# A change to a kernel

A Trainium2 kernel in raw Bass. Each change is traced through the code before it is run; then its result is given, and at the end why.

## The inputs

From the reference program:

~~~python
kernel_name = 'mk_seq_preln_d1_jaxref_r8_daf3a8'
~~~

The reference program's inputs, by name, type and shape:

~~~text
L0_attn_x: float32 [1, 2048, 256]
L0_attn_global_tokens: float32 [1, 16, 256]
L0_attn_ln_scale: float32 [256]
L0_attn_ln_bias: float32 [256]
L0_attn_Wq: float32 [256, 256]
L0_attn_Wk: float32 [256, 256]
L0_attn_Wv: float32 [256, 256]
L0_attn_Wo: float32 [256, 256]
L0_ffn_gate_w: float32 [64, 256]
L0_ffn_w_gate: float32 [64, 176, 256]
L0_ffn_w_up: float32 [64, 176, 256]
L0_ffn_w_down: float32 [64, 256, 176]
L0_ffn_sh_gate: float32 [352, 256]
L0_ffn_sh_up: float32 [352, 256]
L0_ffn_sh_down: float32 [256, 352]
~~~

## The kernel

This version passes the check below. Parts that the changes do not touch are left out, as marked.

~~~python
from contextlib import ExitStack
import concourse.bass as bass
from concourse import mybir
F32 = mybir.dt.float32
BF16 = mybir.dt.bfloat16
I32 = mybir.dt.int32
U32 = mybir.dt.uint32
ALU = mybir.AluOpType
ACT = mybir.ActivationFunctionType
AX = mybir.AxisListType
P = 128
T, D = 2048, 256
NT = T // P
DC = D // P
H, HD, G, WIN = 16, 16, 16, 32
BLK = 64
NB = P // BLK
WK = WIN + BLK
NK = WK + G
RG = 4
NJ = H // RG
HV = HD + 1
EX, TOPK, F, FS = 64, 6, 176, 352
CAP = 2 * ((T * TOPK + EX - 1) // EX)
MAIN = 256
TPE = CAP // P
FT = F - P
W1C = 2 * P + 64 + FT
META = D
ROW = 272
ZW = 2176
ZN = EX * P * ROW // (P * ZW)
LN_EPS = 1e-5
SM_SCALE = float(HD) ** -0.5
NEG = -1e30
BIG = 1 << 15
UN = 4
FC = 3
NL = 6
NTL = 2
NPAIR = (NT - NL - NTL) // 2
NTP = NTL // 2
# ... lines 43 to 48 stand in the diff
        self.off, self.i, self.coef = off, i, coef
    def __add__(self, n):
        return Step(self.off + n, self.i, self.coef)
    def __sub__(self, n):
        return self + -n
    def times(self, per, n=0):
        const = per * self.off + n
        return const if self.i is None else self.i * (per * self.coef) + const
    def turn(self, per, n=0, ring=UN):
        const = per * (self.off // ring) + n
        return const if self.i is None else self.i * (per * self.coef // ring) + const
    @property
    def slot(self):
        return self.off % UN
    @property
    def odd(self):
        return self.off % 2
    def first(self, n=1):
        return self.i is None and self.off < n
def build(nc, x, glob, ln_s, ln_b, wq, wk, wv, wo, gate, w1, w2, shg, shu, shd, out):
    rows = nc.dram_tensor("expert_rows", (EX * CAP, ROW), F32, kind="Internal").ap()
    acc_a = nc.dram_tensor("acc_a", (T + CAP, D), F32, kind="Internal").ap()
    acc_b = nc.dram_tensor("acc_b", (T + CAP, D), F32, kind="Internal").ap()
    with ExitStack() as ctx:
        def sb(name, shape, dt=F32):
            return ctx.enter_context(nc.sbuf_tensor(name, shape, dt))
        def sem(name):
            return ctx.enter_context(nc.semaphore(name))
        def sem2(name, n=2):
            return [sem(f"{name}{j}") for j in range(n)]
        PS = ctx.enter_context(nc.psum_tensor("PS", [P, 8, 512], F32))
        passed = sem("passed")
        def hold(e, sm, value):
            e.wait_ge(sm, value)
            if not isinstance(value, int):
                e.sem_inc(passed, 1)
        ident = sb("ident", [P, P])
        tri = sb("tri", [P, P], BF16)
        ones = sb("ones", [P, P], BF16)
# ... lines 88 to 93 left out
        gT = sb("gT", [P, DC, G])
        wq_s, wk_s, wv_s, wo_s = (sb(n, [P, DC, D]) for n in ("wq_s", "wk_s", "wv_s", "wo_s"))
        gate_s = sb("gate_s", [P, DC, EX])
        shg_s = sb("shg_s", [P, DC, FSP])
        shu_s = sb("shu_s", [P, DC, FSP])
        shd_s = sb("shd_s", [P, 3, D])
        XN = sb("XN", [P, 2, D])
# ... lines 101 to 106 left out
        scale1 = sb("scale1", [P, NT])
        shift1 = sb("shift1", [P, NT])
# ... lines 109 to 117 left out
        KW = sb("KW", [P, 2, DC, NB, NK])
        VS = sb("VS", [P, UN, H, HV])
        VW = sb("VW", [P, UN, NB, H, HV])
        SMX = sb("SMX", [P, NT * D])
        SM = SMX[:, 0:2 * H * NK].rearrange("p (t h k) -> p t h k", t=2, h=H)
        XA = SMX[:, :].rearrange("p (t d) -> p t d", t=NT)
# ... lines 124 to 128 left out
        X1 = sb("X1", [P, NT, D])
        XR = sb("XR", [P, UN, ROW])
# ... lines 131 to 144 left out
        Macc = sb("Macc", [P, EX], BF16)
# ... lines 146 to 148 left out
        slot = sb("slot", [P, UN, TOPK], I32)
# ... lines 150 to 158 left out
        W2 = sb("W2", [P, UN, 2, D])
        XG = sb("XG", [P, UN, 2, ROW])
        XET = sb("XET", [P, 2, DC, MAIN])
        hit = sb("hit", [P, 2, TOPK])
        wsel = sb("wsel", [P, UN, 2])
        lost = sb("lost", [P, 2])
        dest = sb("dest", [P, UN, 2], I32)
        SL = sb("SL", [P, 2, 2, MAIN])
        HE = sb("HE", [P, 2, 2, MAIN])
        YE = sb("YE", [P, UN, 2, D])
        zero = sb("zero", [P, ZW])
        XB = sb("XB", [P, NT, D])
        gkv_loaded, wq_loaded = sem("gkv_loaded"), sem("wq_loaded")
        ln_loaded, wog_loaded = sem("ln_loaded"), sem("wog_loaded")
        w2_clear = sem("w2_clear")
        ident_ready, mask_ready = sem("ident_ready"), sem("mask_ready")
        sh_loaded = sem("sh_loaded")
# ... lines 176 to 182 stand in the diff
        stat1, var1_ready, xn_ready = sem("stat1"), sem("var1_ready"), sem("xn_ready")
        xt_done, xt_evac = sem("xt_done"), sem("xt_evac")
        aot_done, aot_evac = sem("aot_done"), sem("aot_evac")
        qk_done, qk_evac = sem("qk_done"), sem("qk_evac")
        vo_done, v_evac, x1_ready = sem("vo_done"), sem("v_evac"), sem("x1_ready")
        vw_loaded = sem2("vw_loaded", UN)
        s_done, s_read = sem("s_done"), sem("s_read")
# ... lines 190 to 212 left out
        dve_e = sem("dve_e")
        et_done, et_evac = sem("et_done"), sem("et_evac")
        gu_done, gt_done = sem("gu_done"), sem("gt_done")
# ... lines 216 to 222 stand in the diff
        S_ps = PS[:, 0:4, 0:NJ * NK].rearrange("p g (j k) -> p g j k", j=NJ)
        SM_v = SM[:, :, :, :].rearrange("p t (g j) k -> p t g j k", g=RG)
        PT_ps = PS[0:NK, 0:4, :].rearrange("p g (j q) -> p g j q", j=NJ)
        AOT_ps = PS[:, 4, 0:D].rearrange("p (c q) -> p c q", c=DC)
        XT_ps = PS[:, 4, D:2 * D].rearrange("p (c q) -> p c q", c=DC)
        O_ps = PS[:, 4, 0:H * HV].rearrange("p (h v) -> p h v", h=H)
        X2T_ps = PS[:, 5, 0:D].rearrange("p (c q) -> p c q", c=DC)
        gate_ps = PS[:, 5, D:D + EX]
        pos_ps = PS[:, 5, D + EX:D + 2 * EX]
        cnt_ps = PS[:, 5, D + 2 * EX:D + 3 * EX]
        down_ps = PS[:, 6, 0:D]
        V_ps = PS[:, 6, 0:D]
        WO_ps = PS[:, 6, D:2 * D]
        last_pos_ps = PS[:, 6, 0:EX]
        u_ps = PS[:, 6, 0:FSP].rearrange("p (f t) -> p f t", f=FC)
        Q_ps = PS[:, 7, 0:D].rearrange("p (c q) -> p c q", c=DC)
        K_ps = PS[:, 7, D:2 * D].rearrange("p (c q) -> p c q", c=DC)
        g_ps = PS[:, 7, 0:FSP].rearrange("p (f t) -> p f t", f=FC)
        LB, LP, LC, LD, LE, LF = 1, 2, 3, 4, 5, 6
# ... lines 242 to 244 left out
        def live(b):
            return 0 <= b < NT
# ... lines 247 to 251 left out
        def pair_ps(first, h):
            n = (2 - h) * 2 * P
            return PS[:, first + h, 0:n].rearrange("p (f t) -> p f t", t=2 * P)
        def vw_all(b):
            return 48 * (b // UN + 1) - (16 if b % UN == 0 else 0)
        def in_flight(engine, step):
            for j in range(UN):
                step(Step(j))
            with engine.Fori(0, EX // UN - 2) as i:
                for j in range(UN):
                    step(Step(UN + j, i, UN))
            for j in range(UN):
# ... lines 264 to 269 stand in the diff
        block = ctx.enter_context(nc.Block())
        def zero_piece(engine, t, k):
            dst = rows.rearrange("(e t p) r -> t e (p r)", t=TPE, p=P)[t].rearrange("e (h w) -> e h w", h=2)
            return engine.dma_start(dst[:, :, k * ZW:(k + 1) * ZW], zero[:, :])
        @block.sync
        def _(sp):
            def piece(q):
                t, n = PIECES[q]
                sp.dma_start(X1[:, t:t + n, :], x[t * P:(t + n) * P, :].rearrange("(t p) d -> p t d", p=P))\
                  .then_inc(x_loaded[q], 16)
            piece(0)
            sp.dma_start(lns[:, 0, :], ln_s).then_inc(ln_loaded, 16)
            sp.dma_start(lns[:, 1, :], ln_b).then_inc(ln_loaded, 16)
            for q in range(1, len(PIECES)):
                piece(q)
            chunk = "(c p) n -> p c n"
            for dst, src in ((wo_s, wo), (gate_s, gate)):
                sp.dma_start(dst[:, :, :], src.rearrange(chunk, p=P)).then_inc(wog_loaded, 16)
            sp.dma_start(shg_s[:, :, 0:FS], shg.rearrange(chunk, p=P)).then_inc(sh_loaded, 16)
            sp.dma_start(shu_s[:, :, 0:FS], shu.rearrange(chunk, p=P)).then_inc(sh_loaded, 16)
            sp.dma_start(shd_s[:, 0:2, :], shd[0:2 * P, :].rearrange(chunk, p=P)).then_inc(sh_loaded, 16)
            sp.dma_start(shd_s[0:FS - 2 * P, 2, :], shd[2 * P:FS, :]).then_inc(sh_loaded, 16)
            def weights(e, j):
                sp.dma_start(W1[:, j], w1[bass.ds(e, 1)].rearrange("e p c n -> p (e c) n")).then_inc(ew_loaded[j], 16)
                sp.dma_start(W2[:, j, 0, :], w2[bass.ds(e, 1), 0:P].rearrange("e p n -> p (e n)")).then_inc(ew_loaded[j], 16)
                sp.dma_start(W2[0:FT, j, 1, :], w2[bass.ds(e, 1), P:F].rearrange("e p n -> p (e n)")).then_inc(ew_loaded[j], 16)
# ... lines 296 to 299 left out
            def step(s):
                a = s
                if live(a):
                    sp.wait_ge(v_evac, a + 1)
                    if a >= UN:
                        sp.wait_ge(pv_done, RG * (a - UN + 1))
                    v = a % UN
                    sp.dma_start(VW[WIN:WK, v, 0], VS[0:BLK, a % UN]).then_inc(vw_loaded[v], 16)
                    sp.dma_start(VW[0:WK, v, 1], VS[BLK - WIN:P, a % UN]).then_inc(vw_loaded[v], 16)
                    if a > 0:
                        sp.dma_start(VW[0:WIN, v, 0], VS[P - WIN:P, (a - 1) % UN]).then_inc(vw_loaded[v], 16)
                if s == LF + 2:
                    sp.wait_ge(w2_clear, 1)
# ... lines 313 to 315 left out
            n0 = MAIN // P
            sp.wait_ge(routed, 1)
            for j in range(UN):
                expert_rows(j, j, 0, n0)
            sp.wait_ge(cmax_ready, 1)
            most = sp.value_load(cmax[0:1, 0:1], min_val=0, max_val=T)
            with sp.Fori(0, EX // UN - 1) as i:
                for j in range(UN):
                    hold(sp, et_done, i * UN + (j + 1))
                    hold(sp, idx_ready, i * UN + (j + 1))
                    expert_rows(i * UN + (j + UN), j, 0, n0)
                    hold(sp, dn_done, i * UN + (j + 1))
                    weights(i * UN + (j + UN), j)
            with sp.If(most > MAIN):
                with sp.Fori(0, EX // UN) as i:
                    for j in range(UN):
                        hold(sp, idx_ready, i * UN + (EX - UN + j + 1))
                        hold(sp, dn_done, i * UN + (EX - UN + j + 1))
                        expert_rows(i * UN + j, j, n0, TPE - n0)
                        weights(i * UN + j, j)
# ... lines 336 to 351 stand in the diff
            for q in range(4):
                sp.wait_ge(sum_ready, q + 1)
                sp.dma_start(tokens(out, q), held(X1, q)).then_inc(out_stored, 16)
            sp.wait_ge(out_stored, 16 * 4)
        @block.tensor
# ... lines 357 to 363 stand in the diff
            for c in range(DC):
                for d in range(DC):
# ... lines 366 to 372 stand in the diff
                a, b1, b2, c, d1, d2, e1, e2 = (s - k for k in (0, LB, LP, LC, LD, LE, LE, LF))
                if live(b1):
                    pe.wait_ge(qk_evac, b1 + 1)
                    if b1 == 0:
                        pe.wait_ge(glob_evac, 1)
                    else:
                        pe.wait_ge(s_read, RG * b1)
                    if b1 > 1:
                        pe.wait_ge(pt_evac, RG * (b1 - 1))
                    for half in range(2):
                        for k in range(DC):
                            for w in range(NB):
                                for g in (2 * half, 2 * half + 1):
                                    r = slice(32 * g, 32 * g + 32)
                                    mm = pe.matmul(S_ps[:, g, NB * k + w, :],
                                                   QT[r, b1 % 2, k, w].rearrange("p e q -> p (e q)"),
                                                   KW[r, b1 % 2, k, w, :], start=True, stop=True)
                        mm.then_inc(s_done, 1)
                if live(d1):
# ... lines 392 to 395 left out
                    if d1 > 1:
                        pe.wait_ge(pos_read, d1 - 1)
                    for k in range(DC):
                        mm = pe.transpose(X2T_ps[:, k, :], XR[:, d1 % UN, k * P:(k + 1) * P], ident[:, :])
                    mm.then_inc(x2t_done, 1)
                if live(a):
                    pe.wait_ge(xn_ready, a + 1)
                    if c >= 0:
                        pe.wait_ge(ao_ready, c + 1)
                    if a == 0:
                        pe.wait_ge(ident_ready, 1)
                    else:
                        pe.wait_ge(xt_evac, a)
                    for k in range(DC):
                        mm = pe.transpose(XT_ps[:, k, :], XN[:, a % 2, k * P:(k + 1) * P], ident[:, :])
                    mm.then_inc(xt_done, 1)
                    if a < LP:
                        warm(WARM[1])
                if live(c):
                    pe.wait_ge(ao_ready, c + 1)
                    for k in range(DC):
                        mm = pe.transpose(AOT_ps[:, k, :], AO[:, c % 2, k * P:(k + 1) * P], ident[:, :])
                    mm.then_inc(aot_done, 1)
                if early(e2):
                    pe.wait_ge(sh_mul, e2 + 1)
                    for f in range(FC):
                        mm = pe.matmul(down_ps, SH[:, f, :], shd_s[:, f, :], start=(f == 0), stop=(f == FC - 1))
# ... lines 423 to 434 left out
                def transposes(n):
                    pe.wait_ge(exp_ready, RG * b2 + n + 1)
                    if live(b1):
                        pe.wait_ge(s_read, RG * b1 + n + 1)
                    if b2 > 0:
                        pe.wait_ge(pt_evac, RG * (b2 - 1) + n + 1)
# ... lines 441 to 470 left out
                if live(d2):
# ... lines 472 to 475 left out
                    pe.matmul(pos_ps, ones[:, :], Macc[:, :], start=False, stop=True).then_inc(pos_done, 1)
# ... lines 477 to 494 left out
                if early(e1):
# ... lines 496 to 499 left out
                    for f in range(FC):
                        for k in range(DC):
                            mm = pe.matmul(u_ps[:, f, :], shu_s[:, k, f * P:(f + 1) * P], X2T[:, e1, k, :],
                                           start=(k == 0), stop=(k == DC - 1))
                    mm.then_inc(u_done, 1)
                if live(b2):
                    pe.wait_ge(xt_evac, min(a + 1, NT))
# ... lines 507 to 512 stand in the diff
                            for e in range(2):
                                h = 8 * k + 2 * n + e
                                for q in range(NB):
                                    mm = pe.matmul(O_ps[q * BLK:(q + 1) * BLK, h, :],
                                                   PT[0:NK, n, NB * k + q, e * BLK:(e + 1) * BLK],
                                                   VW[0:NK, b2 % UN, q, h, :], start=True, stop=True)
                        mm.then_inc(pv_done, 1)
            def pair_gate(p):
# ... lines 521 to 527 left out
                for h, fs in pair_halves():
                    for f in range(fs.start, fs.stop):
                        for k in range(DC):
                            mm = pe.matmul(pair_ps(0, h)[:, f - fs.start, :], shg_s[:, k, f * P:(f + 1) * P],
# ... lines 532 to 554 left out
            def placed(d2):
# ... lines 556 to 560 left out
                pe.matmul(last_pos_ps, ones[:, :], Macc[:, :], start=False, stop=True).then_inc(pos_done, 1)
# ... lines 562 to 605 left out
            first, second = ([v] for v in pair_halves())
# ... lines 607 to 635 left out
            for p in range(3, NPAIR):
                pair_gate(p)
                pair_up(p, pair_halves())
                if p == NPAIR - 1:
# ... lines 640 to 642 left out
                    pe.matmul(cnt_ps, ones[:, :], Macc[:, :], start=True, stop=True).then_inc(cnt_done, 1)
# ... lines 644 to 647 left out
            def experts(base, nt):
                n = nt * P
                def rows_t(e):
                    pe.wait_ge(xg_loaded[e.slot], e.turn(16, 16 + base * 16 // UN))
                    if base or not e.first(2):
                        pe.wait_ge(et_evac, e.times(1, base - 1))
                    for t in range(nt):
                        for d in range(DC):
                            mm = pe.transpose(PS[:, e.odd, d * MAIN + t * P:d * MAIN + (t + 1) * P],
                                              XG[:, e.slot, t, d * P:(d + 1) * P], ident[:, :])
                    mm.then_inc(et_done, 1)
                def hidden(e):
                    j, q = e.slot, e.odd
                    pe.wait_ge(ew_loaded[j], e.turn(48, 48 + base * 48 // UN))
                    pe.wait_ge(et_evac, e.times(1, base + 1))
                    if base or not e.first(2):
                        pe.wait_ge(h_ready, e.times(2, 2 * base - 2))
                    for u in range(2):
                        for d in range(DC):
                            mm = pe.matmul(PS[:, 2 + q, u * MAIN:u * MAIN + n], W1[:, j, d, u * P:(u + 1) * P],
                                           XET[:, q, d, 0:n], start=(d == 0), stop=(d == DC - 1))
                    mm.then_inc(gu_done, 1)
                    for d in range(DC):
                        mm = pe.matmul(PS[0:W1C - 2 * P, TAIL[q], 0:n], W1[:, j, d, 2 * P:W1C], XET[:, q, d, 0:n],
                                       start=(d == 0), stop=(d == DC - 1))
                    mm.then_inc(gt_done, 1)
                def down(e):
# ... lines 675 to 681 stand in the diff
                        mm = pe.matmul(PS[:, 5 + q, t * D:(t + 1) * D], HE[:, q, 1, t * P:(t + 1) * P],
                                       W2[:, j, 1, :], start=False, stop=True)
                    mm.then_inc(dn_done, 1)
# ... lines 685 to 696 left out
            experts(0, MAIN // P)
            with pe.If(most > MAIN):
                experts(EX, TPE - MAIN // P)
# ... lines 700 to 709 left out
        def _(act):
            chunk = "(c p) n -> p c n"
            for dst, src in ((gT, glob), (wk_s, wk), (wv_s, wv)):
                act.dma_start(dst[:, :, :], src.rearrange(chunk, p=P)).then_inc(gkv_loaded, 16)
            act.dma_start(wq_s[:, :, :], wq.rearrange(chunk, p=P)).then_inc(wq_loaded, 16)
            act.wait_ge(ident_ready, 1)
# ... lines 716 to 723 stand in the diff
                               bias=shift1[:, a:a + 1], scale=scale1[:, a:a + 1]).then_inc(xn_ready, 1)
            normalise(0)
# ... lines 726 to 736 stand in the diff
                for k in range(NJ):
                    h = NJ * g + k
                    i = act.activation(SM[:, b % 2, h], SM[:, b % 2, h], ACT.Exp, bias=smax[:, b % 2, h:h + 1])
                i.then_inc(exp_ready, 1)
            def pt_copies(b, first):
                for n in (first, first + 1):
# ... lines 743 to 745 left out
                    act.copy(PT[0:NK, n], PT_ps[:, n]).then_inc(pt_evac, 1)
            def step(s):
                a, b1, b2, c, d1, d2, e1 = (s - k for k in (0, LB, LP, LC, LD, LE, LE))
                if s == LF + 1:
                    na = (T + CAP) // P * D // 4
                    act.wait_ge(zero_ready, 1)
                    for acc, done in ((acc_a, a_ready), (acc_b, b_ready)):
                        act.dma_start(acc.rearrange("(p n) d -> p (n d)", p=P).rearrange("p (n w) -> p n w", w=na),
                                     zero[:, 0:na].unsqueeze(1).broadcast_to([P, 4, na])).then_inc(done, 16)
                if live(d1):
                    act.wait_ge(x2t_done, d1 + 1)
                    act.copy(X2T[:, d1], X2T_ps).then_inc(x2t_evac, 1)
                if live(a):
                    act.wait_ge(xt_done, a + 1)
# ... lines 760 to 772 left out
                if live(c):
# ... lines 774 to 776 left out
                    act.copy(AOT[:, c % 2], AOT_ps).then_inc(aot_evac, 1)
# ... lines 778 to 782 left out
                if live(b2):
                    pt_copies(b2, 0)
                if live(b1):
                    exps(b1, 0)
                    exps(b1, 1)
                if live(a):
                    act.wait_ge(vo_done, a + 1)
                    if a >= UN:
                        act.wait_ge(vw_loaded[(a + 1) % UN], vw_all(a + 1 - UN))
                    if live(c):
                        act.wait_ge(x1_ready, c + 1)
# ... lines 794 to 800 stand in the diff
                    if a >= 2:
                        act.wait_ge(s_done, 2 * (a - 1))
                    for e in range(2):
                        act.mul(QT[:, a % 2, :, :, e, :], Q_ps.rearrange("p c (k q) -> p c k q", k=NB), parity[:, e:e + 1])
                    if a == 0:
                        act.copy(KW[:, 0, :, 0, 0:WIN], KW[:, 1, :, 1, WK - WIN:WK])
                    else:
                        act.wait_ge(qk_evac, a)
# ... lines 809 to 814 stand in the diff
                    if live(d2):
                        act.wait_ge(pos_read, d2 + 1)
                    if d1 > 0:
# ... lines 818 to 821 left out
                if live(b1):
                    exps(b1, 2)
                    exps(b1, 3)
# ... lines 825 to 827 left out
            def rows_out(d1):
                act.wait_ge(x2t_done, d1 + 1)
                act.copy(X2T[:, d1], X2T_ps).then_inc(x2t_evac, 1)
            def attended_out(c):
                act.wait_ge(aot_done, c + 1)
                act.wait_ge(vo_done, c + LC - 1)
                act.copy(AOT[:, c % 2], AOT_ps).then_inc(aot_evac, 1)
# ... lines 835 to 862 left out
            most = act.value_load(cmax[0:1, 0:1], min_val=0, max_val=T)
            def experts(base, nt):
                n = nt * P
                def silus(e):
                    q = e.odd
                    act.wait_ge(gu_done, e.times(1, base + 1))
                    if base or not e.first(2):
                        act.wait_ge(h_ready, e.times(2, 2 * base - 2))
                    act.activation(SL[:, q, 0, 0:n], PS[:, 2 + q, 0:n], ACT.Silu).then_inc(silu_ready, 1)
                    act.wait_ge(gt_done, e.times(1, base + 1))
                    act.activation(SL[0:FT, q, 1, 0:n], PS[0:FT, TAIL[q], 0:n], ACT.Silu).then_inc(silu_ready, 1)
                def weighted(e):
                    act.wait_ge(dn_done, e.times(1, base + 1))
                    act.wait_ge(idx_ready, e.times(1, base + 1))
# ... lines 877 to 884 stand in the diff
                    weighted(e)
                silus(Step(0))
                in_flight(act, step)
            experts(0, MAIN // P)
            with act.If(most > MAIN):
                experts(EX, TPE - MAIN // P)
# ... lines 891 to 902 left out
        def _(dve):
            dve.memset(KW[:, :, :, :, :], 0.0)
            dve.memset(VS[:, :, :, HD:HV], 1.0)
            dve.memset(VW[WK:NK, :, :, :, HD:HV], 1.0)
            dve.memset(VW[0:WIN, 0, 0], 1.0)
            dve.wait_ge(ident_ready, 1)
            dve.tensor_reduce(parity[:, :], ident[:, :].rearrange("p (b e d) -> p e b d", e=2, d=HD), AX.XY, ALU.add)\
               .then_inc(dconst, 2)
            class Chain:
                def __init__(self, sem, s, per, base=0):
                    self.sem, self.s, self.per, self.n, self.base = sem, s, per, 0, base
                def __call__(self, ins, held=False):
                    self.n += 1
                    ins.then_inc(self.sem, 1)
                    value = self.s.times(self.per, self.base + self.n)
                    if held:
                        hold(dve, self.sem, value)
                    else:
# ... lines 921 to 945 stand in the diff
            def link(ins):
                linked[0] += 1
                ins.then_inc(dve_l, 1)
                dve.wait_ge(dve_l, linked[0])
            def signal(ins, sm, value):
                ins.then_inc(sm, 1)
# ... lines 952 to 959 stand in the diff
                link(dve.bn_stats(stats3[:, :], x1))
                if c > 0:
                    dve.wait_ge(x2_ready, c)
                link(dve.bn_aggr(mv3[:, :], stats3[:, :]))
                dve.tensor_scalar(veps[:, :], mv3[:, 1:2], LN_EPS, None, ALU.add).then_inc(var_ready, 1)
            def weights(d2):
                wts = XR[:, d2 % UN, META + TOPK:META + 2 * TOPK]
                dve.wait_ge(gexp_ready, d2 + 1)
                link(dve.scalar_tensor_tensor(out=wsum[:, :], in0=gsum[:, :], scalar=1e-20, in1=esum[:, :],
                                              op0=ALU.mult, op1=ALU.add))
                link(dve.reciprocal(winv[:, :], wsum[:, :]))
                dve.tensor_scalar(wts, etop[:, :], winv[:, 0:1], None, ALU.mult).then_inc(wts_ready, 1)
            def marks(d2, ps=pos_ps):
                dve.wait_ge(pos_done, d2 + 1)
                signal(dve.tensor_tensor(hotp[:, :, :], hot[:, d2 % 2],
                                         ps.unsqueeze(1).broadcast_to([P, TOPK, EX]), ALU.mult), pos_read, d2 + 1)
            def choice(d1):
# ... lines 977 to 980 left out
                dve.tensor_scalar(gmax[:, :], top[:, 0:1], -1.0, None, ALU.mult).then_inc(gmax_ready, 1)
# ... lines 982 to 1001 left out
            def rows(c):
# ... lines 1003 to 1006 left out
                dve.tensor_scalar(XR[:, c % UN, 0:D], X1[:, c, :], mv3[:, 0:1], rstd3[:, 0:1],
                                  ALU.subtract, ALU.mult).then_inc(x2_ready, 1)
            def attended(b2):
                dve.wait_ge(pv_done, RG * (b2 + 1))
                if b2 >= 2:
                    dve.wait_ge(aot_done, b2 - 1)
                link(dve.reciprocal(rden[:, :], O_ps[:, :, HD]))
                dve.tensor_tensor(AO[:, b2 % 2, :].rearrange("p (h v) -> p h v", h=H), O_ps[:, :, 0:HD],
                                  rden[:, :].unsqueeze(2).broadcast_to([P, H, HD]), ALU.mult).then_inc(ao_ready, 1)
            def step(s):
                b1, b2, c, d1, d2, e1, e2 = (s - k for k in (LB, LP, LC, LD, LE, LE, LF))
                if live(b1):
# ... lines 1019 to 1023 left out
                    for g in range(RG):
                        if g % 2 == 0:
                            dve.wait_ge(s_done, 2 * b1 + g // 2 + 1)
                        if g == 0 and b1 >= 2:
                            dve.wait_ge(pt_done, RG * (b1 - 1))
                        sm, sp_ = SM_v[:, b1 % 2, g], S_ps[:, g]
                        if b1 == 0:
                            sm, sp_ = split(sm), split(sp_)
                        dve.scalar_tensor_tensor(out=sm, in0=sp_, scalar=SM_SCALE,
                                                 in1=mk,
                                                 op0=ALU.mult, op1=ALU.add).then_inc(s_read, 1)
                if early(e2):
                    dve.wait_ge(shd_done, e2 + 1)
                    dve.scalar_tensor_tensor(out=X1[:, e2, :], in0=down_ps, scalar=res_shift[:, e2:e2 + 1], in1=X1[:, e2, :],
                                             op0=ALU.add, op1=ALU.add).then_inc(sh_add, 1)
                if live(b1):
                    for k in range(2):
                        dve.wait_ge(s_read, RG * b1 + 2 * k + 2)
                        if k == 0 and b1 >= 2:
                            dve.wait_ge(exp_ready, RG * (b1 - 1))
# ... lines 1044 to 1049 stand in the diff
                        dve.wait_ge(sh_mul, e1)
                    dve.scalar_tensor_tensor(out=SG1[:, :, :], in0=TH[:, :, :], scalar=1.0, in1=g_ps,
                                             op0=ALU.add, op1=ALU.mult).then_inc(sg_ready, 1)
# ... lines 1053 to 1065 left out
                if early(e1):
# ... lines 1067 to 1070 left out
                    dve.scalar_tensor_tensor(out=SH[:, :, :], in0=SG1[:, :, :], scalar=0.5, in1=u_ps,
                                             op0=ALU.mult, op1=ALU.mult).then_inc(sh_mul, 1)
                if live(b2):
                    attended(b2)
            def pair_add(p):
                dve.wait_ge(d2_done, p + 1)
                for t in range(2):
                    b = NL + 2 * p + t
                    dve.scalar_tensor_tensor(out=X1[:, b, :], in0=PS[:, 7, t * D:(t + 1) * D],
                                             scalar=res_shift[:, b:b + 1], in1=X1[:, b, :],
                                             op0=ALU.add, op1=ALU.add).then_inc(sh_add, 1)
            def pair_product(p):
                for h, fs in pair_halves():
# ... lines 1084 to 1086 left out
                    dve.scalar_tensor_tensor(out=SG2[:, fs, :], in0=TH2[:, fs, :], scalar=1.0, in1=pair_ps(0, h),
                                             op0=ALU.add, op1=ALU.mult).then_inc(sg2_ready, 1)
            def pair_hidden(p):
                for h, fs in pair_halves():
# ... lines 1091 to 1094 left out
                    dve.scalar_tensor_tensor(out=SH2[:, fs, :], in0=SG2[:, fs, :], scalar=0.5, in1=pair_ps(2, h),
                                             op0=ALU.mult, op1=ALU.mult).then_inc(sh2_ready, 1)
# ... lines 1097 to 1141 left out
            def experts(base, nt, first):
                n = nt * P
                def choices(e):
# ... lines 1145 to 1147 left out
                    if base or not e.first(UN):
                        dve.wait_ge(y_stored[j], e.turn(16 * nt, base // UN * 32))
# ... lines 1150 to 1157 left out
                    dve.scalar_tensor_tensor(out=dest[:, j, 0:nt], in0=lost[:, 0:nt], scalar=-1.0, in1=token,
                                             op0=ALU.add, op1=ALU.add).then_inc(idx_ready, 1)
                    link.end()
                def rows_t(e):
                    dve.wait_ge(et_done, e.times(1, base + 1))
                    if base or not e.first(2):
                        dve.wait_ge(gt_done, e.times(1, base - 1))
                    dve.tensor_copy(XET[:, e.odd, :, 0:n],
                                    PS[:, e.odd, :].rearrange("p (c n) -> p c n", c=DC)[:, :, 0:n]).then_inc(et_evac, 1)
                def products(e):
                    q = e.odd
                    dve.wait_ge(silu_ready, e.times(2, 2 * base + 1))
                    if base or not e.first(2):
                        dve.wait_ge(dn_done, e.times(1, base - 1))
                    dve.tensor_tensor(HE[:, q, 0, 0:n], SL[:, q, 0, 0:n], PS[:, 2 + q, MAIN:MAIN + n], ALU.mult)\
                       .then_inc(h_ready, 1)
                    dve.wait_ge(silu_ready, e.times(2, 2 * base + 2))
# ... lines 1175 to 1194 left out
            def add_a(q):
                x1, xa = (v[:, q * NQ:(q + 1) * NQ, :] for v in (X1, XA))
                dve.wait_ge(a_in[q], 16)
                dve.wait_ge(sh_add, min(NT, (q + 1) * NQ))
                dve.tensor_tensor(x1, x1, xa, ALU.add).then_inc(a_added, 1)
            def add_b(q):
# ... lines 1201 to 1203 left out
                dve.tensor_tensor(x1, x1, xb, ALU.add).then_inc(sum_ready, 1)
            def tail_product(p):
                for h, fs in pair_halves():
# ... lines 1207 to 1210 left out
                    dve.tensor_tensor(SH2[:, fs, :], TH2[:, fs, :], pair_ps(2, h), ALU.mult).then_inc(sh2_ready, 1)
# ... lines 1212 to 1223 left out
        def _(pool):
# ... lines 1225 to 1237 left out
            def norms(first, n):
                r = slice(first, first + n)
                mean, var, p = mv1[:, r, 0], mv1[:, r, 1], power[:, 0:n]
                pool.wait_ge(var1_ready, first + n)
                link(pool.tensor_scalar(vt1[:, r], var, LN_EPS, None, ALU.add))
                pool.tensor_scalar(neg1[:, r], mean, -1.0, None, ALU.mult)
                link(pool.tensor_tensor(rt1[:, r], vt1[:, r], p, ALU.pow))
                link(pool.tensor_tensor(vt1[:, r], var, rt1[:, r], ALU.mult))
                link(pool.tensor_tensor(vt1[:, r], vt1[:, r], rt1[:, r], ALU.mult))
                link(pool.tensor_scalar(vt1[:, r], vt1[:, r], LN_EPS, None, ALU.add))
                link(pool.tensor_tensor(rt2[:, r], vt1[:, r], p, ALU.pow))
                pool.tensor_tensor(res_shift[:, r], neg1[:, r], rt1[:, r], ALU.mult)
                link(pool.tensor_tensor(scale1[:, r], rt1[:, r], rt2[:, r], ALU.mult))
                pool.tensor_scalar(res_scale[:, r], rt1[:, r], 1.0, None, ALU.add)
                pool.tensor_tensor(shift1[:, r], neg1[:, r], scale1[:, r], ALU.mult).then_inc(norm_ready, 1)
            norms(0, 1)
            norms(1, NQ - 1)
# ... lines 1255 to 1258 left out
            for e in range(2):
                mk = mask[e * BLK:(e + 1) * BLK, :, 0:WK]
                link(pool.affine_select(out=mk, in_=mk, compare_op=ALU.is_gt, fill=NEG, base=0,
                                        pattern=[[0, NB], [1, WK]], channel_multiplier=-1))
                link(pool.affine_select(out=mk, in_=mk, compare_op=ALU.is_ge, fill=NEG, base=WIN,
                                        pattern=[[0, NB], [-1, WK]], channel_multiplier=1))
            pool.memset(mask[:, 0, 0:WIN], NEG).then_inc(mask_ready, 1)
            pool.wait_ge(zero_ready, 1)
            pool.wait_ge(wq_loaded, 16)
# ... lines 1268 to 1274 stand in the diff
                c, d1, d2 = s - LC, s - LD, s - LE
                if live(c):
                    pool.wait_ge(var_ready, c + 1)
# ... lines 1278 to 1283 left out
                if live(d1):
                    if d1 >= UN:
                        pool.wait_ge(slot_stored[d1 % UN], 96 * (d1 // UN))
                    pool.tensor_copy(XR[:, d1 % UN, META + 2 * TOPK:META + 2 * TOPK + 1], token1[:, d1:d1 + 1])\
                        .then_inc(token_ready, 1)
                if live(d2):
# ... lines 1290 to 1293 left out
                    pool.tensor_tensor(Macc[:, :], Macc[:, :], M[:, d2 % 2, :], ALU.add).then_inc(macc_ready, 1)
# ... lines 1295 to 1299 left out
                    for k in range(TOPK):
                        pool.indirect_dma_start(rows, bass.IndirectOffsetOnAxis(ap=slot[:, d2 % UN, k:k + 1], axis=0),
                                                XR[:, d2 % UN, :], None, bounds_check=EX * CAP - 1,
# ... lines 1303 to 1306 left out
            pool.sem_inc(routed, 1)
            pool.wait_ge(cmax_ready, 1)
# ... lines 1309 to 1326 stand in the diff
                    hold(pool, y_stored[before.slot], before.turn(16 * n1, 16 * n1 + 16 * n0 * EX // UN))
                added(e, acc_a, n1, EX)
            n0 = MAIN // P
            n1 = TPE - n0
# ... lines 1331 to 1348 stand in the diff
    from concourse import mybir as _mybir
    from concourse.bass_utils import run_bass_kernel_spmd as _run
    a = {k: _np.asarray(v) for k, v in inputs.items()}
    wg = a["L0_ffn_w_gate"].transpose(0, 2, 1)
    wu = a["L0_ffn_w_up"].transpose(0, 2, 1)
    w1 = _np.zeros((EX, D, W1C), wg.dtype)
# ... lines 1355 to 1358 left out
    data = [
        ("x", a["L0_attn_x"].reshape(T, D)), ("glob", a["L0_attn_global_tokens"].reshape(G, D).T),
        ("ln_s", a["L0_attn_ln_scale"].reshape(DC, P).T), ("ln_b", a["L0_attn_ln_bias"].reshape(DC, P).T),
        ("wq", a["L0_attn_Wq"].T), ("wk", a["L0_attn_Wk"].T), ("wv", a["L0_attn_Wv"].T), ("wo", a["L0_attn_Wo"].T),
        ("gate", a["L0_ffn_gate_w"].T),
        ("w1", w1.reshape(EX, DC, P, W1C).transpose(0, 2, 1, 3)),
        ("w2", a["L0_ffn_w_down"].transpose(0, 2, 1)),
        ("shg", a["L0_ffn_sh_gate"].T), ("shu", a["L0_ffn_sh_up"].T), ("shd", a["L0_ffn_sh_down"].T),
# ... lines 1367 to 1377 left out
~~~

## The check

Each version is built for the chip and then run in the instruction-level simulator with its race detector on. The run must end, and the outputs must be finite and agree with the reference within bounds. A version can fail by a data race, a semaphore race, a deadlock, NaN or inf, wrong values, a read of memory that it has not written, or a refusal by the build. The simulator fills memory that was never written with NaN and refuses most reads of bytes that still belong to an earlier tile. The race detector takes semaphore waits and drains, with what follows from them, as order. Queue order serves between TensorE's matmuls and transposes, except in the row-tile case below; on another engine it does not order a compute instruction's write after an earlier compute instruction's read, whatever the distance. It also counts as data races, when nothing orders them, two engines on one PSUM bank and 32-partition quadrant, reads included; two matmuls from different row tiles of one tiling mode into one bank and quadrant; and two Pool instructions in which different Q7 cores both read or both write the same 16 partitions, the cores being counted from each operand's start partition. A wait on an engine's compute instruction covers its earlier compute instructions. Most reads of SBUF or PSUM bytes last written under another tensor's name are refused, padding included.

## Change 1, to the kernel above

~~~diff
--- before.py
+++ after.py
@@ -43,6 +43,8 @@
 NQ = NT // 4
 WARM = (10, 3, 5)
 PIECES = ((0, 1), (1, 3), (4, 4), (8, 4), (12, 4))
+NORMED = (0, 1, NQ, 2 * NQ)
+BY_DVE = range(2, 6)
 FSP = FC * P
 class Step:
     def __init__(self, off, i=None, coef=0):
@@ -176,7 +178,7 @@
         init_done = sem("init_done")
         dconst = sem("dconst")
         zero_ready, tile_zeroed = sem("zero_ready"), sem2("tile_zeroed", TPE)
-        glob_done, glob_evac = sem("glob_done"), sem("glob_evac")
+        glob_done, glob_evac, glob_values = sem("glob_done"), sem("glob_evac"), sem("glob_values")
         x_loaded = sem2("x_loaded", len(PIECES))
         dve_l = sem("dve_l")
         norm_ready = sem("norm_ready")
@@ -216,7 +218,7 @@
         silu_ready, h_ready = sem("silu_ready"), sem("h_ready")
         dn_done, y_ready = sem("dn_done"), sem("y_ready")
         y_stored = sem2("y_stored", UN)
-        a_closed, b_closed = sem("a_closed"), sem("b_closed")
+        b_closed = sem("b_closed")
         a_in, b_in = sem2("a_in", 4), sem2("b_in", 4)
         a_added, sum_ready, out_stored = sem("a_added"), sem("sum_ready"), sem("out_stored")
         cst = sem("cst")
@@ -264,6 +266,10 @@
                 step(Step(EX - UN + j))
         def has(e):
             return e.i is not None or 0 <= e.off < EX
+        def quarter(v, q):
+            return v[0:T, :].rearrange("(p t) d -> p t d", p=P)[:, q * NQ:(q + 1) * NQ, :]
+        def held(v, q):
+            return v[:, q * NQ:(q + 1) * NQ, :]
         TAIL = (4, 7)
         NE = 3
         ctx.enter_context(nc.allow_low_precision(reason="whole numbers up to 16"))
@@ -336,16 +342,9 @@
                 sp.wait_ge(ew_loaded[0], 48)
             with sp.Else():
                 sp.wait_ge(ew_loaded[0], 48)
-            def quarter(v, q):
-                return v[0:T, :].rearrange("(p t) d -> p t d", p=P)[:, q * NQ:(q + 1) * NQ, :]
             def tokens(v, q):
                 n = T // 4
                 return v[q * n:(q + 1) * n, :].rearrange("(t p) d -> p t d", p=P)
-            def held(v, q):
-                return v[:, q * NQ:(q + 1) * NQ, :]
-            sp.wait_ge(a_closed, 1)
-            for q in range(4):
-                sp.dma_start(held(XA, q), quarter(acc_a, q)).then_inc(a_in[q], 16)
             sp.wait_ge(b_closed, 1)
             for q in range(4):
                 sp.dma_start(held(XB, q), quarter(acc_b, q)).then_inc(b_in[q], 16)
@@ -357,7 +356,7 @@
         def _(pe):
             def warm(n):
                 for _ in range(n):
-                    pe.matmul(PS[:, 5, 0:P], ident[:, :], ident[:, :], start=True, stop=True)
+                    pe.matmul(PS[0:WK, 5, 0:P], ident[:, 0:WK], ident[:, :], start=True, stop=True)
             pe.wait_ge(ident_ready, 1)
             warm(WARM[0])
             pe.wait_ge(gkv_loaded, 16 * 3)
@@ -366,7 +365,7 @@
                     pe.matmul(PS[:, 0, c * G:(c + 1) * G], wk_s[:, d, c * P:(c + 1) * P], gT[:, d, :],
                               start=(d == 0), stop=(d == DC - 1))
             for d in range(DC):
-                mm = pe.matmul(PS[WK:NK, 1, 0:D], gT[:, d, :], wv_s[:, d, :], start=(d == 0), stop=(d == DC - 1),
+                mm = pe.matmul(PS[WK:NK, 5, 0:D], gT[:, d, :], wv_s[:, d, :], start=(d == 0), stop=(d == DC - 1),
                                tile_position=(0, WK))
             mm.then_inc(glob_done, 1)
             def step(s):
@@ -507,6 +506,8 @@
                     if live(c):
                         pe.wait_ge(aot_evac, c + 1)
                     pe.wait_ge(vw_loaded[b2 % UN], vw_all(b2))
+                    if b2 == 0:
+                        pe.wait_ge(glob_values, 1)
                     for n in range(RG):
                         pe.wait_ge(pt_evac, RG * b2 + n + 1)
                         for k in range(DC):
@@ -675,7 +676,7 @@
                     j, q = e.slot, e.odd
                     pe.wait_ge(h_ready, e.times(2, 2 * base + 2))
                     if base or not e.first(2):
-                        pe.wait_ge(y_ready, e.times(1, base - 1))
+                        pe.wait_ge(y_ready, e.times(nt, base * (MAIN // P) - nt))
                     for t in range(nt):
                         pe.matmul(PS[:, 5 + q, t * D:(t + 1) * D], HE[:, q, 0, t * P:(t + 1) * P], W2[:, j, 0, :],
                                   start=True, stop=False)
@@ -716,8 +717,8 @@
             act.activation(etop[:, 0:1], power[:, 0:1], ACT.Exp)
             act.wait_ge(dconst, 2)
             def normalise(a):
-                if a in (0, 1, NQ):
-                    act.wait_ge(norm_ready, min(a, 2) + 1)
+                if a in NORMED:
+                    act.wait_ge(norm_ready, NORMED.index(a) + 1)
                 if a >= 2:
                     act.wait_ge(xt_done, a - 1)
                 act.activation(XN[:, a % 2, :], X1[:, a, :], ACT.Identity,
@@ -726,11 +727,9 @@
             def globals_in():
                 act.wait_ge(glob_done, 1)
                 gk = PS[:, 0, 0:DC * G].rearrange("p (c g) -> p c g", c=DC)
-                for t in range(UN):
+                for t in range(2):
                     for k in range(NB):
-                        if t < 2:
-                            act.copy(KW[:, t, :, k, WK:NK], gk)
-                        a = act.copy(VW[WK:NK, t, k, :, 0:HD], PS[WK:NK, 1, 0:D].rearrange("p (h v) -> p h v", h=H))
+                        a = act.copy(KW[:, t, :, k, WK:NK], gk)
                 a.then_inc(glob_evac, 1)
             def exps(b, g):
                 act.wait_ge(max_ready, 2 * b + g // 2 + 1)
@@ -794,7 +793,7 @@
                     act.copy(VS[:, a % UN, :, 0:HD], V_ps.rearrange("p (h v) -> p h v", h=H)).then_inc(v_evac, 1)
                 if live(b2):
                     pt_copies(b2, 2)
-                if live(a + 1):
+                if live(a + 1) and a > 0 and a + 1 not in BY_DVE:
                     normalise(a + 1)
                 if live(a):
                     act.wait_ge(qk_done, a + 1)
@@ -809,6 +808,8 @@
                         act.copy(KW[:, a % 2, :, 0, 0:WIN], KW[:, 1 - a % 2, :, 1, WK - WIN:WK])
                     act.copy(KW[:, a % 2, :, 0, WIN:WK], K_ps[:, :, 0:BLK])
                     act.copy(KW[:, a % 2, :, 1, 0:WK], K_ps[:, :, BLK - WIN:P]).then_inc(qk_evac, 1)
+                if a == 0:
+                    normalise(a + 1)
                 if live(d1):
                     act.wait_ge(gmax_ready, d1 + 1)
                     act.wait_ge(topi_ready, d1 + 1)
@@ -877,8 +878,8 @@
                     if base or not e.first(UN):
                         act.wait_ge(y_stored[e.slot], e.turn(16 * nt, base // UN * 32))
                     for t in range(nt):
-                        i = act.mul(YE[:, e.slot, t, :], PS[:, 5 + e.odd, t * D:(t + 1) * D], wsel[:, e.slot, t:t + 1])
-                    i.then_inc(y_ready, 1)
+                        act.mul(YE[:, e.slot, t, :], PS[:, 5 + e.odd, t * D:(t + 1) * D],
+                                wsel[:, e.slot, t:t + 1]).then_inc(y_ready, 1)
                 def step(e):
                     if has(e + 1):
                         silus(e + 1)
@@ -921,25 +922,33 @@
                         dve.wait_ge(self.sem, value)
                 def end(self):
                     assert self.n == self.per, (self.n, self.per)
-            for q, (first, n) in enumerate(PIECES):
+            def moments(q):
+                first, n = PIECES[q]
                 dve.wait_ge(x_loaded[q], 16)
                 for t in range(first, first + n):
                     dve.bn_stats(stats[:, t, :], X1[:, t, :]).then_inc(stat1, 1)
                 for t in range(first, first + n):
                     dve.wait_ge(stat1, t + 1)
                     dve.bn_aggr(mv1[:, t, :], stats[:, t, :]).then_inc(var1_ready, 1)
-                if q == 0:
-                    dve.memset(zero[:, :], 0.0).then_inc(zero_ready, 1)
-                if q == 1:
-                    dve.memset(Macc[:, :], 0.0)
-                    dve.memset(ones[:, :], 1.0)
-                    dve.memset(XR[:, :, META:ROW], 0.0)
-                    dve.memset(shg_s[:, :, FS:FSP], 0.0)
-                    dve.memset(shu_s[:, :, FS:FSP], 0.0)
-                    dve.memset(shd_s[FS - 2 * P:P, 2, :], 0.0)
-                    dve.memset(HE[:, :, 1, :], 0.0)
-                    dve.memset(W2[:, :, 1, :], 0.0).then_inc(w2_clear, 1)
-            dve.wait_ge(w2_clear, 1)
+            moments(0)
+            moments(1)
+            dve.wait_ge(glob_done, 1)
+            for t in range(UN):
+                for k in range(NB):
+                    i = dve.tensor_copy(VW[WK:NK, t, k, :, 0:HD], PS[WK:NK, 5, 0:D].rearrange("p (h v) -> p h v", h=H))
+            i.then_inc(glob_values, 1)
+            dve.memset(zero[:, :], 0.0).then_inc(zero_ready, 1)
+            moments(2)
+            def clear():
+                dve.memset(Macc[:, :], 0.0)
+                dve.memset(ones[:, :], 1.0)
+                dve.memset(XR[:, :, META:ROW], 0.0)
+                dve.memset(shg_s[:, :, FS:FSP], 0.0)
+                dve.memset(shu_s[:, :, FS:FSP], 0.0)
+                dve.memset(shd_s[FS - 2 * P:P, 2, :], 0.0)
+                dve.memset(HE[:, :, 1, :], 0.0)
+                dve.memset(W2[:, :, 1, :], 0.0).then_inc(w2_clear, 1)
+                dve.wait_ge(w2_clear, 1)
             def split(v):
                 return v.rearrange("p (c k) n -> p c k n", c=DC)
             linked = [0]
@@ -952,8 +961,8 @@
                 dve.wait_ge(sm, value)
             def residual(c):
                 dve.wait_ge(vo_done, c + LC + 1)
-                if c in (0, 1, NQ):
-                    dve.wait_ge(norm_ready, min(c, 2) + 1)
+                if c in NORMED:
+                    dve.wait_ge(norm_ready, NORMED.index(c) + 1)
                 x1 = X1[:, c, :]
                 signal(dve.scalar_tensor_tensor(out=x1, in0=x1, scalar=res_scale[:, c:c + 1], in1=WO_ps,
                                                 op0=ALU.mult, op1=ALU.add), x1_ready, c + 1)
@@ -1044,6 +1053,18 @@
                         h = slice(8 * k, 8 * k + 8)
                         dve.tensor_reduce(smax[:, b1 % 2, h], SM[:, b1 % 2, h, :], AX.X, ALU.max, negate=True)\
                            .then_inc(max_ready, 1)
+                if live(b1) and b1 + 2 in BY_DVE:
+                    n = b1 + 2
+                    if n in NORMED:
+                        dve.wait_ge(norm_ready, NORMED.index(n) + 1)
+                    dve.wait_ge(xt_done, n - 1)
+                    dve.tensor_scalar(XN[:, n % 2, :], X1[:, n, :], scale1[:, n:n + 1], shift1[:, n:n + 1],
+                                      ALU.mult, ALU.add).then_inc(xn_ready, 1)
+                if b1 == 0:
+                    moments(3)
+                    moments(4)
+                if b1 == 1:
+                    clear()
                 if early(e1):
                     dve.wait_ge(tanh_ready, e1 + 1)
                     if e1 > 0:
@@ -1268,7 +1289,8 @@
             pool.wait_ge(wog_loaded, 16 * 2)
             for k in range(ZN):
                 zero_piece(pool, 0, k).then_inc(tile_zeroed[0], 16)
-            norms(NQ, NT - NQ)
+            norms(NQ, NQ)
+            norms(2 * NQ, 2 * NQ)
             for k in range(ZN):
                 zero_piece(pool, 1, k).then_inc(tile_zeroed[1], 16)
             def step(s):
@@ -1309,18 +1331,17 @@
             most = pool.value_load(cmax[0:1, 0:1], min_val=0, max_val=T)
             def added(e, target, nt, base):
                 for t in range(nt):
+                    hold(pool, y_ready, e.times(nt, base * n0 + t + 1))
                     pool.indirect_dma_start(target, bass.IndirectOffsetOnAxis(ap=dest[:, e.slot, t:t + 1], axis=0),
                                             YE[:, e.slot, t, :], None, bounds_check=T + CAP - 1, oob_is_err=True,
                                             compute_op=ALU.add).then_inc(y_stored[e.slot], 16)
             def main(e):
-                hold(pool, y_ready, e.times(1, 1))
                 hold(pool, idx_ready, e.times(1, 1))
                 if not e.first(2):
                     before = e - 2
                     hold(pool, y_stored[before.slot], before.turn(16 * n0, 16 * n0))
                 added(e, acc_b if e.odd else acc_a, n0, 0)
             def rest(e):
-                hold(pool, y_ready, e.times(1, EX + 1))
                 hold(pool, idx_ready, e.times(1, EX + 1))
                 if not e.first():
                     before = e - 1
@@ -1331,18 +1352,27 @@
             pool.wait_ge(a_ready, 16)
             pool.wait_ge(b_ready, 16)
             in_flight(pool, main)
-            def close(nt):
-                for j, closed in ((0, None), (2, a_closed), (1, None), (3, b_closed)):
+            def close_a(nt):
+                for j in (0, 2):
                     pool.wait_ge(y_stored[j], 16 * nt * EX // UN)
-                    if closed is not None:
-                        pool.sem_inc(closed, 1)
+            def close_b(nt):
+                for j in (1, 3):
+                    pool.wait_ge(y_stored[j], 16 * nt * EX // UN)
+                pool.sem_inc(b_closed, 1)
+            def load_a():
+                for q in range(4):
+                    pool.dma_start(held(XA, q), quarter(acc_a, q)).then_inc(a_in[q], 16)
             with pool.If(most > MAIN):
                 for j in range(UN):
                     pool.wait_ge(y_stored[j], 16 * n0 * EX // UN)
                 in_flight(pool, rest)
-                close(n0 + n1)
+                close_a(n0 + n1)
+                load_a()
+                close_b(n0 + n1)
             with pool.Else():
-                close(n0)
+                close_a(n0)
+                load_a()
+                close_b(n0)
 def kernel(**inputs):
     import numpy as _np
     import concourse.bacc as _bacc
~~~

### Trace

1. The hunks, in order.
- Constants: `NORMED = (0, 1, 4, 8)` and `BY_DVE = range(2, 6)`.
- Semaphores: `glob_values` added, `a_closed` removed.
- `quarter` and `held` move to outer scope, and SP's loads of `XA` go.
- `warm` writes `PS[0:96, 5, 0:128]`. The global V product goes to `PS[96:112, 5, 0:256]`.
- PE waits `glob_values` at b2 = 0.
- `down` waits `y_ready` in units of nt.
- ACT `normalise`: new `norm_ready` counts, tiles 2 to 5 skipped, tile 1 moved behind `qk_evac`.
- `globals_in` keeps only the KW copies. `y_ready` rises once per tile.
- DVE: `moments(q)`, VW copies, late `moments(3)` and `moments(4)`, `clear()` at b1 = 1, and XN for tiles 2 to 5.
- Pool: norms split 4 + 8, a `y_ready` hold per tile, `close_a`, `load_a`, `close_b`.

2. Bank 5. Does `warm` meet the DVE read of `PS[WK:NK, 5, 0:D]`? `warm` names partitions 0 to 95, quadrants 0 to 2, and the read is in quadrant 3. The Trainium skill's PSUM page says different quadrants of one bank may be accessed together, and that `start` clears bits only in the quadrants written. Operands `ident[:, 0:96]` and `ident[:, :]` give 96 x 128, which fits. X2T and the gate use bank 5 only from s = 4, and PE has waited `glob_values` at s = 2. Closed.

3. VW rows 96 to 111. DVE memsets column HD:HV and copies 0:HD under the same name. `pe.wait_ge(glob_values, 1)` precedes the first PV matmul and covers both. The SP DMAs write rows 0 to 95. The copies wait `glob_done`, which needs `ident_ready` and ACT's early loads, not DVE's later work. No cycle.

4. Norms. `moments(0..2)` raise `var1_ready` to 8, enough for `norms(4, 4)`. `norms(8, 8)` needs 16, which come from `moments(3)` and `moments(4)` at DVE s = 1. Up to there DVE needs `s_done` 2, `xt_done` 1 and the mask, and Pool issues `mask_ready` before its wait for 16. Norm tile 4 is first needed at s = 3 (`norm_ready` 3). No cycle.

5. `clear()`. Is anything read before s = 2? The first Pool use of XR's META columns is d1 = 0, s = 4, after `var_ready` 1 from DVE's s = 3. `ones`, the shared pads and Macc serve from s = 5. SP waits `w2_clear` at s = 8 before its expert weights. Closed.

6. `y_ready`. Main, nt = 2: at e = 2, `e.times(2, -2)` is 2, so expert 0 is complete. At e = 63 it is 124, so expert 61 is complete. Rest, nt = 1, base 64: e = 0 gives 127, above the 126 that expert 62 needs; e = 1 gives 128, expert 63. Pool waits 2e + t + 1, or 128 + e + 1. The counts hold, and the last main value is 128.

7. Accumulators. Main sends slots 0 and 2 to `acc_a`, and `close_a` waits both before `load_a`. On the rest path, e = 63 in slot 3 also adds into `acc_a`, and `close_a` does not wait slot 3. The old `a_closed` had the same reach, so the change adds nothing there; whether `most > MAIN` is taken depends on data not printed. The `a_in` counts stay 16 each.

8. XN data for tiles 2 to 5. Tile 2 overwrites buffer 0, and `dve.wait_ge(xt_done, 1)` shows that tile 0 was transposed. Tile 3 waits `xt_done` 2, tile 5 waits 4. Is `scale1[:, 2]` ordered? There is no `norm_ready` 2 wait on DVE, but Pool makes `mask_ready` after `norms(1, 3)`, and the b1 = 0 mask read needs it; that wait stands in left-out lines 1019 to 1023. ACT never executes the `norm_ready` 3 wait, as tile 4 is DVE's. Its tile 6 follows `vo_done` 6, hence PE's `xn_ready` wait for tile 5, hence DVE's `norm_ready` 3 wait.

9. The count `xn_ready` now has two engines behind it: ACT tiles 0 and 1, DVE 2 to 5, ACT from 6. Each PE wait is `a + 1`.
- DVE tile 3 waits `xt_done` 2, so PE has consumed value 2.
- ACT tile 6 follows `vo_done` 6, so value 6 was consumed.
- DVE tile 2 waits only `xt_done` 1, which proves value 1.
Can tile 2's increment precede ACT's tile 1?

10. ACT step 0 emits `qk_evac` 1 and only afterwards `normalise(1)`. PE step 1 starts with the S matmuls, which wait `qk_evac` 1 and `glob_evac` 1 and raise `s_done` to 2, before its `pe.wait_ge(xn_ready, 2)`. DVE at b1 = 0 needs `s_done` 1 and 2, its own `s_read`, then `xt_done` 1, and increments `xn_ready`. No `exp_ready` wait applies, since that needs b1 >= 2. `qk_evac` 1 does not cover `normalise(1)`, which comes later on ACT. So value 2 can be ACT tile 0 plus DVE tile 2, and PE would read `XN[:, 1]` before ACT has written it.

11. The one printed dependency that might close this is `glob_evac`: were `globals_in()` called behind `normalise(1)`, its increment would cover tile 1. The call stands in left-out lines. The function needs only `glob_done`, and the printed step-0 tail after `qk_evac` shows `normalise` and no call. ACT's work is short next to DVE's four masked products and two reductions, so timing favours ACT, but timing is not order. Before the change ACT alone raised `xn_ready`, so this question is new.

12. Weighing. PSUM placement, clears, `y_ready` arithmetic and Pool loads close. What remains is the first handover of `xn_ready` from ACT to DVE: the wait for 2 in PE step 1 can be met by either engine's increment. A late `globals_in()` would remove it, so this is not certain. The forecast is a semaphore race at `xn_ready`, with a pass as the near alternative.

Verdict before the run: it fails with a semaphore race (chance of passing: 45 in 100).

### Result

The version failed with a semaphore race.

~~~text
SemaphoreRace: DVE (I-4664) increments semaphore 127:xn_ready from 2 to 3 and is not ordered after PE (I-505)'s wait for it >= 2, which can be met by Activation (I-3296) (incremented it to 2) and also by this update: on hardware the wait may pass after either.
~~~

## Trying a fix

Step 10 found this fault. The message's DVE increment of xn_ready from 2 to 3 is tile 2's; Activation's to 2 is `normalise(1)`, and PE's wait is for tile 1. DVE must be ordered behind Activation's second increment, which a wait on xn_ready itself supplies.

~~~diff
--- before.py
+++ after.py
@@ -1058,4 +1058,5 @@
                     if n in NORMED:
                         dve.wait_ge(norm_ready, NORMED.index(n) + 1)
+                    dve.wait_ge(xn_ready, n)
                     dve.wait_ge(xt_done, n - 1)
                     dve.tensor_scalar(XN[:, n % 2, :], X1[:, n, :], scale1[:, n:n + 1], shift1[:, n:n + 1],
~~~

For n = 2 the wait needs both ACT increments, so DVE's increment follows all that PE's wait for 2 counts. For n = 3 to 5 DVE waits on its own earlier increments. ACT's `normalise(1)` needs `norm_ready` 2 and step 0's matmuls, none behind DVE's tile 2, so no cycle shows. The return to ACT at tile 6 follows `vo_done` 6. The remaining risk is a second fault that the first one hid, in the moved loads or left-out lines. Chance of passing: 82 in 100.

The patched version passed the check.

The run confirms that the order closes the race; the patched version was not run on a chip. The patch cures the fault. It gives up DVE's tile 2 ahead of ACT's tile 1. For tiles 3 to 5 it adds only waits on DVE's earlier increments. "DVE must be ordered behind Activation's second increment" is too strong: order behind PE's wait for 2, such as `dve.wait_ge(xt_done, 2)` for tile 2, would serve too.

## Why change 1 failed

The rule is that of at-least waits: an increment that the wait did not count is safe if ordered after the wait, or after the increments that the wait counted. Before the change ACT alone raised `xn_ready`, and its own order protected every count.

A chip could be harmed (not run): the Trainium skill's architecture page says engines run in parallel and synchronize only through semaphores. If ACT is late, PE can transpose `XN[:, 1]` before ACT has finished it.

The trace in hindsight. The forecast was right. Steps 9 and 10 decided it, and both hold. Step 11 left open an unseen `globals_in()` call; the result settles that it does not order the pair. Step 8 rested on the left-out mask wait. Its "There is no `norm_ready` 2 wait on DVE" is true only up to `residual(1)`, which makes that wait later, and the failure does not turn on it. Step 7's doubt, expert 63 adding into `acc_a` while `close_a` waits slots 0 and 2, stands in the patched version too; whether that branch was taken is not shown.

To carry over. When part of a loop's tiles moves to a second engine that increments the same semaphore, check at the handover that its first increment is ordered after the consumer's wait for the old engine's last one, or after that last increment itself, especially if the old engine's work was also moved later.
